# A change to a kernel

A Trainium2 kernel in Tile for eight cores. Each change is traced through the code before it is run; then its result is given, and at the end why.

## The inputs

From the reference program:

~~~python
kernel_name = 'mk_cond_resid_d4_seqx_r4_45e015'
~~~

The reference program's inputs, by name, type and shape, before any split over the cores:

~~~text
x: bfloat16 [2, 1024, 256]
cond_1024: bfloat16 [2, 256]
L0_cond_W_q: bfloat16 [256, 256]
L0_cond_b_q: bfloat16 [256]
L0_cond_W_kv: bfloat16 [256, 512]
L0_cond_b_kv: bfloat16 [512]
L0_cond_no_op_k: bfloat16 [1, 16, 1, 16]
L0_cond_no_op_v: bfloat16 [1, 16, 1, 16]
L0_cond_W_proj: bfloat16 [256, 256]
L0_cond_b_proj: bfloat16 [256]
L1_cond_router_w: bfloat16 [8, 256]
L1_cond_router_t_w: bfloat16 [8, 256]
L1_cond_router_bias: bfloat16 [8]
L1_cond_sw1: bfloat16 [512, 256]
L1_cond_sw3: bfloat16 [512, 256]
L1_cond_sw2: bfloat16 [256, 512]
L1_cond_rw1: bfloat16 [8, 128, 256]
L1_cond_rw2: bfloat16 [8, 256, 128]
L2_cond_weight_matrix: bfloat16 [512, 256]
L2_cond_W_proj: bfloat16 [256, 256]
L2_cond_b_proj: bfloat16 [256]
L3_cond_Wx: bfloat16 [256, 1024]
L3_cond_Wh: bfloat16 [256, 1024]
L3_cond_b: bfloat16 [1024]
~~~

## The kernel

This version passes the check below.

~~~python
import concourse.bass as bass
import concourse.tile as tile
from concourse import mybir
BF = mybir.dt.bfloat16
F32 = mybir.dt.float32
U32 = mybir.dt.uint32
AF = mybir.ActivationFunctionType
OP = mybir.AluOpType
NC = 8
S = 64
HALF = 2.0 ** -0.5
EARLY = 16
def input_shard_spec():
    return {}
class Front:
    def __init__(self, tc, ins, pl, condT, ident_bf, banks):
        self.tc, self.nc, self.ins, self.pool, self.tiles = tc, tc.nc, ins, pl, {}
        self.condT, self.ident_bf = condT, ident_bf
        self.banks, self.turn = banks, 0
    def tile(self, shape, dt, name):
        if name not in self.tiles:
            self.tiles[name] = self.pool.tile(shape, dt, name=name)
        return self.tiles[name]
    def ps(self, shape, dt=F32, bank=None):
        if bank is None:
            bank = self.turn % 6
            self.turn += 1
        n = 1
        for d in shape[1:]:
            n *= d
        t = self.banks[bank]
        t = t[0:shape[0], 0:n] if dt == F32 else t[0:shape[0], 0:(n + 1) // 2].bitcast(dt)
        if len(shape) == 2:
            return t
        return t.rearrange("p (a b) -> p a b", b=shape[2])
    def load(self, Wh, xin, t0):
        nc, ins = self.nc, self.ins
        def w(q, name, key, pat, **kw):
            ap = ins[key].rearrange(pat, **kw)
            t = self.tile(list(ap.shape), BF, name=name)
            q.dma_start(out=t[:], in_=ap)
            setattr(self, name, t)
        self.rows = self.tile([12, 128], BF, name="rows")
        self.crow = self.tile([2, 256], BF, name="crow")
        self.brow = self.tile([128, 1024], BF, name="brow")
        self.rb = self.tile([128, 8], BF, name="rb")
        nc.scalar.dma_start(out=self.crow[:], in_=ins["cond_1024"][:, :])
        self.load_x(xin, t0)
        r0 = 0
        self.col = {}
        for k, n, q in [("L0_cond_b_kv", 4, nc.scalar), ("L0_cond_no_op_k", 2, nc.scalar), ("L0_cond_no_op_v", 2, nc.gpsimd),
                        ("L0_cond_b_q", 2, nc.gpsimd), ("L0_cond_b_proj", 2, nc.gpsimd)]:
            ap = ins[k].rearrange("(m p) -> m p", p=128) if "_b_" in k else ins[k].rearrange("a (m h) b d -> (a m b) (h d)", m=2)
            q.dma_start(out=self.rows[r0:r0 + n, :], in_=ap)
            self.col[k] = r0
            r0 += n
        w(nc.scalar, "Wkv", "L0_cond_W_kv", "(m p) n -> p m n", p=128)
        w(nc.sync, "Wq", "L0_cond_W_q", "(m p) n -> p m n", p=128)
        w(nc.sync, "Wpr", "L0_cond_W_proj", "(m p) n -> p m n", p=128)
        w(nc.gpsimd, "rtw", "L1_cond_router_w", "e d -> e d")
        w(nc.gpsimd, "rttw", "L1_cond_router_t_w", "e d -> e d")
        w(nc.sync, "sw1", "L1_cond_sw1", "(a p) d -> p a d", p=128)
        w(nc.sync, "sw3", "L1_cond_sw3", "(a p) d -> p a d", p=128)
        w(nc.sync, "rw1", "L1_cond_rw1", "e p d -> p e d")
        nc.gpsimd.dma_start(out=self.rb[:], in_=ins["L1_cond_router_bias"].rearrange("(o e) -> o e", o=1).to_broadcast([128, 8]))
        w(nc.gpsimd, "lrow", "L2_cond_b_proj", "(m p) -> m p", p=128)
        nc.vector.memset(self.brow[:], 0.0)
        nc.gpsimd.dma_start(out=self.brow[0:1, :], in_=ins["L3_cond_b"].rearrange("(o e) -> o e", o=1))
        w(nc.sync, "sw2", "L1_cond_sw2", "(a p) h -> p a h", p=128)
        self.rw2 = self.tile([128, 8, 2, 128], BF, name="rw2")
        nc.sync.dma_start(out=self.rw2[:], in_=ins["L1_cond_rw2"].rearrange("e (a p) h -> p e a h", p=128))
        w(nc.sync, "Wp2", "L2_cond_W_proj", "(m p) n -> p m n", p=128)
        w(nc.sync, "Wm", "L2_cond_weight_matrix", "(m p) n -> p m n", p=128)
        w(nc.sync, "Wx", "L3_cond_Wx", "(m p) n -> p m n", p=128)
        nc.sync.dma_start(out=Wh[:], in_=ins["L3_cond_Wh"].rearrange("(m p) n -> p m n", p=128))
    def load_x(self, xin, t0):
        for b in range(2):
            self.nc.sync.dma_start(out=xin[S * b:S * b + S, :], in_=self.ins["x"][b, bass.ds(t0, S), :])
    def consts(self):
        nc = self.nc
        self.ident = ident = self.tile([128, 128], F32, name="ident")
        for t in (self.ident_bf, ident):
            nc.gpsimd.memset(t[:], 1.0)
            nc.gpsimd.affine_select(out=t[:], in_=t[:], pattern=[[-1, 128]], compare_op=OP.is_equal, fill=0.0, base=0, channel_multiplier=1)
        warm = self.tile([1, 2], F32, name="warm")
        nc.vector.memset(warm[:], 0.0)
        nc.scalar.activation(warm[:], warm[:], AF.Sigmoid)
        self.ones = self.tile([128, 128], BF, name="ones")
        nc.vector.memset(self.ones[:], 1.0)
        self.Kd = self.tile([128, 2, 2, 16], BF, name="Kd")
        self.Vd = self.tile([128, 2, 2, 16], BF, name="Vd")
        nc.vector.memset(self.Kd[:], 0.0)
        nc.vector.memset(self.Vd[:], 0.0)
    def consts2(self):
        nc = self.nc
        self.mask = mask = self.tile([128, 8], F32, name="mask")
        nc.gpsimd.memset(mask[:], 1.0)
        nc.gpsimd.affine_select(out=mask[:], in_=mask[:], pattern=[[-16, 8]], compare_op=OP.is_ge, fill=0.0, base=0, channel_multiplier=1)
        nc.gpsimd.affine_select(out=mask[:], in_=mask[:], pattern=[[16, 8]], compare_op=OP.is_ge, fill=0.0, base=15, channel_multiplier=-1)
        self.bsel = bsel = self.tile([2, 128], F32, name="bsel")
        nc.gpsimd.memset(bsel[:], 1.0)
        nc.gpsimd.affine_select(out=bsel[:], in_=bsel[:], pattern=[[1, 128]], compare_op=OP.is_ge, fill=0.0, base=0, channel_multiplier=-S)
        nc.gpsimd.affine_select(out=bsel[:], in_=bsel[:], pattern=[[-1, 128]], compare_op=OP.is_ge, fill=0.0, base=S - 1, channel_multiplier=S)
        self.iot = self.tile([128, 2, 8], F32, name="iot")
        nc.gpsimd.iota(self.iot[:], pattern=[[0, 2], [1, 8]], base=0, channel_multiplier=0, allow_small_or_imprecise_dtypes=True)
    def columns(self):
        nc, ib, condT = self.nc, self.ident_bf, self.condT
        ct = self.ps([128, 64], BF)
        for m in range(2):
            nc.tensor.transpose(ct[:, 24 + 2 * m:26 + 2 * m], self.crow[:, 128 * m:128 * m + 128], ib[0:2, 0:2])
        nc.tensor.transpose(ct[:, 0:12], self.rows[:], ib[0:12, 0:12])
        nc.vector.tensor_copy(condT[:], ct[:, 24:28].rearrange("p (m b) -> p m b", m=2))
        self.cols = self.tile([128, 12], F32, name="cols")
        nc.vector.tensor_copy(self.cols[:], ct[:, 0:12])
    def c(self, k, i, n=1):
        return self.cols[:, self.col[k] + i:self.col[k] + i + n]
    def keys(self):
        nc, condT = self.nc, self.condT
        kvp = self.ps([128, 4, 2])
        for j in range(4):
            for m in range(2):
                nc.tensor.matmul(kvp[:, j, :], lhsT=self.Wkv[:, m, 128 * j:128 * j + 128], rhs=condT[:, m, :], start=(m == 0), stop=(m == 1))
        kvd = self.tile([128, 4, 2], F32, name="kvd")
        off = self.tile([128, 4], F32, name="off")
        nc.vector.tensor_sub(off[:], self.c("L0_cond_b_kv", 0, 4), self.c("L0_cond_no_op_k", 0, 4))
        nc.vector.tensor_tensor(kvd[:], kvp[:], off[:].unsqueeze(2).to_broadcast([128, 4, 2]), OP.add)
        for m in range(2):
            nc.vector.tensor_tensor(self.Kd[:, :, m, 8 * m:8 * m + 8], self.mask[:].unsqueeze(1).to_broadcast([128, 2, 8]),
                                    kvd[:, m, :].unsqueeze(2).to_broadcast([128, 2, 8]), OP.mult)
        for m in range(2):
            nc.vector.tensor_tensor(self.Vd[:, :, m, 8 * m:8 * m + 8], self.mask[:].unsqueeze(1).to_broadcast([128, 2, 8]),
                                    kvd[:, 2 + m, :].unsqueeze(2).to_broadcast([128, 2, 8]), OP.mult)
        self.v0 = self.tile([128, 2], BF, name="v0")
        nc.vector.tensor_copy(self.v0[:], self.c("L0_cond_no_op_v", 0, 2))
    def values(self):
        nc = self.nc
        Wpr = self.Wpr
        self.PV = self.tile([16, 2, 256], BF, name="PV")
        pv = self.ps([16, 2, 256])
        for b in range(2):
            for m in range(2):
                nc.tensor.matmul(pv[:, b, :], lhsT=self.Vd[:, b, m, :], rhs=Wpr[:, m, :], start=(m == 0), stop=(m == 1))
        nc.vector.tensor_copy(self.PV[:], pv[:])
        oc = self.ps([128, 2])
        for j in range(2):
            for m in range(2):
                nc.tensor.matmul(oc[:, j:j + 1], lhsT=Wpr[:, m, 128 * j:128 * j + 128], rhs=self.v0[:, m:m + 1], start=(m == 0), stop=(m == 1))
        self.ocol = self.tile([128, 2], F32, name="ocol")
        nc.vector.tensor_tensor(self.ocol[:], oc[:], self.c("L0_cond_b_proj", 0, 2), OP.add)
    def utter(self):
        nc, condT = self.nc, self.condT
        up = self.ps([128, 2, 2])
        for j in range(2):
            for m in range(2):
                nc.tensor.matmul(up[:, j, :], lhsT=self.Wp2[:, m, 128 * j:128 * j + 128], rhs=condT[:, m, :], start=(m == 0), stop=(m == 1))
        lt = self.ps([128, 2], BF)
        nc.tensor.transpose(lt[:], self.lrow[:], self.ident_bf[0:2, 0:2])
        lcol = self.tile([128, 2], F32, name="lcol")
        nc.vector.tensor_copy(lcol[:], lt[:])
        u0 = self.tile([128, 2, 2], F32, name="u0")
        nc.vector.tensor_tensor(u0[:], up[:], lcol[:].unsqueeze(2).to_broadcast([128, 2, 2]), OP.add)
        ue = self.tile([128, 2, 2], F32, name="ue")
        nc.scalar.activation(ue[:], u0[:], AF.Erf, scale=HALF)
        self.uT = self.tile([128, 2, 2], BF, name="uT")
        nc.vector.scalar_tensor_tensor(self.uT[:], ue[:], 1.0, u0[:], OP.add, OP.mult)
    def utter2(self):
        nc = self.nc
        cu = self.ps([2, 256])
        for m in range(2):
            nc.tensor.matmul(cu[:], lhsT=self.uT[:, m, :], rhs=self.Wm[:, m, :], start=(m == 0), stop=(m == 1))
        self.cu = self.tile([2, 256], F32, name="cu")
        nc.vector.tensor_scalar(self.cu[:], cu[:], 0.5, None, OP.mult)
    def router_w(self):
        nc = self.nc
        self.sel8 = self.tile([8, 8, 128], BF, name="sel8")
        nc.gpsimd.tensor_copy(self.sel8[:], self.ident[0:8, 0:8].unsqueeze(2).to_broadcast([8, 8, 128]))
        rp = self.ps([128, 2, 16], BF)
        for m in range(2):
            nc.tensor.transpose(rp[:, m, 0:8], self.rtw[:, 128 * m:128 * m + 128], self.ident_bf[0:8, 0:8])
            nc.tensor.transpose(rp[:, m, 8:16], self.rttw[:, 128 * m:128 * m + 128], self.ident_bf[0:8, 0:8])
        self.rT = self.tile([128, 2, 8], F32, name="rT")
        rtT = self.tile([128, 2, 8], BF, name="rtT")
        nc.vector.tensor_copy(self.rT[:], rp[:, :, 0:8])
        nc.vector.tensor_copy(rtT[:], rp[:, :, 8:16])
        tp = self.ps([2, 8])
        for m in range(2):
            nc.tensor.matmul(tp[:], lhsT=self.condT[:, m, :], rhs=rtT[:, m, :], start=(m == 0), stop=(m == 1))
        self.tb = self.tile([2, 8], F32, name="tb")
        nc.vector.tensor_copy(self.tb[:], tp[:])
    def transposed(self, dst, blocks, eng):
        nc = self.nc
        p = self.ps([128, len(blocks), 128], BF)
        for i, blk in enumerate(blocks):
            nc.tensor.transpose(p[:, i, :], blk, self.ident_bf[:])
        if eng is nc.scalar:
            nc.scalar.copy(dst, p[:])
        else:
            eng.tensor_copy(dst, p[:])
    def fill(self, n, rhs):
        w = rhs.shape[-1]
        for _ in range(n):
            self.nc.tensor.matmul(self.junk[:, 8:8 + w], lhsT=self.ident_bf[:], rhs=rhs, start=True, stop=True, skip_group_check=True)
    def up_w(self):
        nc = self.nc
        self.s1T = self.tile([128, 8, 128], BF, name="s1T")
        self.s3T = self.tile([128, 8, 128], BF, name="s3T")
        self.transposed(self.s1T[:], [self.sw1[:, a, 128 * m:128 * m + 128] for a in range(4) for m in range(2)], nc.scalar)
        self.transposed(self.s3T[:], [self.sw3[:, a, 128 * m:128 * m + 128] for a in range(4) for m in range(2)], nc.vector)
    def up_w2(self):
        nc = self.nc
        self.r1T = self.tile([128, 16, 128], BF, name="r1T")
        for i in range(2):
            self.transposed(self.r1T[:, 8 * i:8 * i + 8], [self.rw1[:, e, 128 * m:128 * m + 128] for e in range(4 * i, 4 * i + 4) for m in range(2)],
                            nc.vector if i else nc.scalar)
    def down_s(self):
        nc = self.nc
        self.s2T = self.tile([128, 4, 256], BF, name="s2T")
        self.transposed(self.s2T[:].rearrange("p a (m d) -> p (a m) d", m=2), [self.sw2[:, m, 128 * a:128 * a + 128] for a in range(4) for m in range(2)], nc.scalar)
        self.r2T = self.tile([128, 8, 256], BF, name="r2T")
    def down_r(self, i):
        self.transposed(self.r2T[:, 4 * i:4 * i + 4, :].rearrange("h e (a d) -> h (e a) d", a=2),
                        [self.rw2[:, e, a, :] for e in range(4 * i, 4 * i + 4) for a in range(2)], self.nc.vector if i else self.nc.scalar)
    def run(self, xin, xz, x3t, first, xzs):
        nc, ib = self.nc, self.ident_bf
        def prep(f, *a):
            if first:
                f(*a)
        prep(self.columns)
        xp = self.ps([128, 2, 128], BF)
        for m in range(2):
            nc.tensor.transpose(xp[:, m, :], xin[:, 128 * m:128 * m + 128], ib[:])
        xTb = self.tile([128, 2, 128], BF, name="xTb")
        nc.vector.tensor_copy(xTb[:], xp[:])
        prep(self.keys)
        q = self.ps([128, 2, 128])
        for j in range(2):
            for m in range(2):
                nc.tensor.matmul(q[:, j, :], lhsT=self.Wq[:, m, 128 * j:128 * j + 128], rhs=xTb[:, m, :], start=(m == 0), stop=(m == 1))
        qT = self.tile([128, 2, 128], BF, name="qT")
        nc.scalar.activation(qT[:, 0, :], q[:, 0, :], AF.Identity, bias=self.c("L0_cond_b_q", 0))
        nc.vector.tensor_scalar(qT[:, 1, :], q[:, 1, :], self.c("L0_cond_b_q", 1), None, OP.add)
        sc = self.ps([16, 128])
        for b in range(2):
            for m in range(2):
                nc.tensor.matmul(sc[:, S * b:S * b + S], lhsT=self.Kd[:, b, m, :], rhs=qT[:, m, S * b:S * b + S], start=(m == 0), stop=(m == 1))
        w1 = self.tile([16, 128], BF, name="w1")
        nc.scalar.activation(w1[:], sc[:], AF.Sigmoid)
        prep(self.values)
        prep(self.router_w)
        prep(self.up_w)
        a = self.ps([128, 2, 128])
        for j in range(2):
            for b in range(2):
                nc.tensor.matmul(a[:, j, S * b:S * b + S], lhsT=self.PV[:, b, 128 * j:128 * j + 128], rhs=w1[:, S * b:S * b + S], start=True, stop=True)
        x1 = self.tile([128, 2, 128], F32, name="x1")
        x1b = self.tile([128, 2, 128], BF, name="x1b")
        for j in range(2):
            nc.vector.scalar_tensor_tensor(x1[:, j, :], a[:, j, :], self.ocol[:, j:j + 1], xTb[:, j, :], OP.add, OP.add)
        nc.scalar.copy(x1b[:], x1[:])
        lg = self.ps([128, 8])
        nc.tensor.matmul(lg[:], lhsT=self.bsel[:], rhs=self.tb[:], start=True, stop=False)
        for m in range(2):
            nc.tensor.matmul(lg[:], lhsT=x1[:, m, :], rhs=self.rT[:, m, :], start=False, stop=(m == 1))
        s = self.tile([128, 8], F32, name="s")
        nc.scalar.activation(s[:], lg[:], AF.Sigmoid)
        se = self.tile([128, 8], F32, name="se")
        nc.vector.tensor_add(se[:], s[:], self.rb[:])
        mx = self.tile([128, 8], F32, name="mx")
        ix = self.tile([128, 8], U32, name="ix")
        nc.vector.max(mx[:], se[:])
        nc.vector.max_index(ix[:], mx[:], se[:])
        ixf = self.tile([128, 2], F32, name="ixf")
        nc.vector.tensor_copy(ixf[:], ix[:, 0:2])
        oh = self.tile([128, 2, 8], F32, name="oh")
        nc.vector.tensor_tensor(oh[:], self.iot[:], ixf[:].unsqueeze(2).to_broadcast([128, 2, 8]), OP.is_equal)
        tk = self.tile([128, 8], F32, name="tk")
        nc.vector.tensor_add(tk[:], oh[:, 0, :], oh[:, 1, :])
        ssel = self.tile([128, 8], F32, name="ssel")
        den = self.tile([128, 4], F32, name="den")
        nc.vector.tensor_mul(ssel[:], s[:], tk[:])
        nc.vector.reduce_sum(den[:, 0:1], ssel[:], mybir.AxisListType.X)
        nc.vector.tensor_scalar(den[:, 1:2], den[:, 0:1], 1e-9, None, OP.add)
        nc.vector.tensor_scalar(den[:, 3:4], den[:, 0:1], 1e-9, None, OP.is_gt)
        nc.vector.reciprocal(den[:, 2:3], den[:, 1:2])
        g1 = self.tile([128, 8], F32, name="gl")
        gh = self.tile([128, 8], F32, name="gh")
        nc.vector.tensor_scalar(gh[:], tk[:], 0.5, None, OP.mult)
        nc.vector.scalar_tensor_tensor(g1[:], ssel[:], den[:, 2:3], gh[:], OP.mult, OP.subtract)
        comb = self.tile([128, 8], F32, name="comb")
        nc.vector.scalar_tensor_tensor(comb[:], g1[:], den[:, 3:4], gh[:], OP.mult, OP.add)
        prep(self.up_w2)
        u1, u3 = self.ps([128, 4, 128]), self.ps([128, 4, 128])
        for u, w in ((u1, "s1T"), (u3, "s3T")):
            for e in range(4):
                for m in range(2):
                    nc.tensor.matmul(u[:, e, :], lhsT=getattr(self, w)[:, 2 * e + m, :], rhs=x1b[:, m, :], start=(m == 0), stop=(m == 1))
        sg = self.tile([128, 4, 128], F32, name="sg")
        nc.scalar.activation(sg[:], u1[:], AF.Sigmoid)
        t1 = self.tile([128, 4, 128], F32, name="t1")
        nc.vector.tensor_mul(t1[:], sg[:], u1[:])
        hs = self.tile([128, 4, 128], BF, name="hs")
        nc.vector.tensor_mul(hs[:], t1[:], u3[:])
        prep(self.down_s)
        gs = []
        for i in range(2):
            r = self.ps([128, 4, 128])
            for e in range(4):
                for m in range(2):
                    nc.tensor.matmul(r[:, e, :], lhsT=self.r1T[:, 8 * i + 2 * e + m, :], rhs=x1b[:, m, :], start=(m == 0), stop=(m == 1))
            er = self.tile([128, 4, 128], F32, name=f"er{i}")
            nc.scalar.activation(er[:], r[:], AF.Erf, scale=HALF)
            g = self.tile([128, 4, 128], F32, name=f"g{i}")
            nc.vector.scalar_tensor_tensor(g[:], er[:], 1.0, r[:], OP.add, OP.mult)
            gs.append(g)
        cp = self.ps([8, 128])
        nc.tensor.transpose(cp[:], comb[:], self.ident[:])
        combT = self.tile([8, 128], BF, name="combT")
        nc.vector.tensor_scalar(combT[:], cp[:], 0.5, None, OP.mult)
        y = self.ps([128, 2, 128], bank=6)
        hr = self.tile([128, 8, 128], BF, name="hr")
        for i in range(2):
            cb = self.ps([128, 4, 128])
            for e in range(4):
                nc.tensor.matmul(cb[:, e, :], lhsT=self.sel8[:, 4 * i + e, :], rhs=combT[:], start=True, stop=True)
            nc.vector.tensor_mul(hr[:, 4 * i:4 * i + 4, :], gs[i][:], cb[:])
        for i in range(2):
            prep(self.down_r, i)
        for j in range(2):
            for e in range(4):
                nc.tensor.matmul(y[:, j, :], lhsT=self.s2T[:, e, 128 * j:128 * j + 128], rhs=hs[:, e, :], start=(e == 0), stop=False)
            for e in range(8):
                nc.tensor.matmul(y[:, j, :], lhsT=self.r2T[:, e, 128 * j:128 * j + 128], rhs=hr[:, e, :], start=False, stop=(e == 7))
        prep(self.utter)
        prep(self.utter2)
        prep(self.fill, 2, hr[:].rearrange("p m n -> p (m n)")[:, 0:480])
        x2 = self.tile([128, 2, 128], F32, name="x2")
        x2b = self.tile([128, 2, 128], BF, name="x2b")
        nc.vector.scalar_tensor_tensor(x2b[:], y[:], 1.0 / 3.0, x1[:], OP.mult, OP.add)
        nc.vector.scalar_tensor_tensor(x2[:], y[:], 1.0 / 3.0, x1[:], OP.mult, OP.add)
        y2 = self.ps([128, 2, 128], bank=3)
        for j in range(2):
            nc.tensor.matmul(y2[:, j, :], lhsT=self.cu[:, 128 * j:128 * j + 128], rhs=self.bsel[:], start=(j == 0), stop=False, skip_group_check=True)
        zs = [self.ps([128, 4, 128], bank=k) for k in (4, 6)]
        halves = [(1, 0), (3, 2)]
        for z, gates in zip(zs, halves):
            for i in range(8 // 2):
                j = 2 * gates[i // 2] + i % 2
                nc.tensor.matmul(z[:, i, :], lhsT=self.brow[:, 128 * j:128 * j + 128], rhs=self.ones[:], start=(i == 0), stop=False, skip_group_check=True)
        for m in range(2):
            for j in range(2):
                nc.tensor.matmul(y2[:, j, :], lhsT=self.Wm[:, 2 + m, 128 * j:128 * j + 128], rhs=x2b[:, m, :], start=False, stop=(m == 1), skip_group_check=True)
        prep(self.fill, 3, x2b[:].rearrange("p m n -> p (m n)"))
        x3 = self.tile([128, 2, 128], F32, name="x3")
        x3b = self.tile([128, 2, 128], BF, name="x3b")
        nc.vector.tensor_tensor(x3b[:], y2[:], x2[:], OP.add)
        nc.vector.tensor_tensor(x3[:], y2[:], x2[:], OP.add)
        for z, gates in zip(zs, halves):
            for i in range(4):
                j = 2 * gates[i // 2] + i % 2
                for m in range(2):
                    nc.tensor.matmul(z[:, i, :], lhsT=self.Wx[:, m, 128 * j:128 * j + 128], rhs=x3b[:, m, :], start=False, stop=(m == 1), skip_group_check=True)
        for n, d in [(EARLY, xzs), (S, xz)]:
            if d is None:
                continue
            dst = d.rearrange("p (t k b) -> p k b t", k=8, b=2)
            src = [z[:].rearrange("p k (b t) -> p k b t", b=2)[:, :, :, 0:n] for z in zs]
            nc.scalar.copy(dst[:, 0:4], src[0])
            nc.vector.tensor_copy(dst[:, 4:8], src[1])
        yt = self.ps([128, 256], bank=5)
        for j in range(2):
            nc.tensor.transpose(yt[:, 128 * j:128 * j + 128], x3[:, j, :], self.ident[:])
        nc.scalar.copy(x3t, yt[:])
        prep(self.fill, 3, x3b[:].rearrange("p m n -> p (m n)"))
def kernel(tc: tile.TileContext, ins: dict, outs: list) -> None:
    nc = tc.nc
    out = outs[0]
    pid = nc.partition_id()
    with tc.sbuf_pool(name="sb", bufs=1) as sb, tc.sbuf_pool(name="pl", bufs=1) as pl, tc.psum_pool(name="pz", bufs=1) as pz:
        zg = pz.tile([128, 512], F32, name="zg")
        Wh = sb.tile([128, 2, 1024], BF, name="Wh")
        ident_bf = sb.tile([128, 128], BF, name="ident_bf")
        condT = sb.tile([128, 2, 2], BF, name="condT")
        xza = sb.tile([128, S * 16], BF, name="xza")
        xzs = sb.tile([128, EARLY * 16], BF, name="xzs")
        Cs = sb.tile([128, 4], F32, name="Cs")
        x3a = sb.tile([128, 256], F32, name="x3a")
        xzb = sb.tile([128, 2 * S * 16], BF, name="xzb")
        x3b = sb.tile([128, 2 * 256], F32, name="x3b")
        exza = sb.tile([128, NC, S * 16], BF, name="exza")
        ex3a = sb.tile([128, NC, 256], F32, name="ex3a")
        exzb = sb.tile([128, NC, 2 * S * 16], BF, name="exzb")
        ex3b = sb.tile([128, NC, 512], F32, name="ex3b")
        lt = lstm_tiles(sb)
        banks = [pz.tile([128, 512], F32, name=f"bank{i}") for i in range(7)]
        fr = Front(tc, ins, pl, condT, ident_bf, banks)
        fr.junk = zg
        nc.vector.memset(zg[:, 0:8], 0.0)
        nc.vector.memset(Cs[:], 0.0)
        xin = sb.tile([128, 256], BF, name="xin")
        fr.consts()
        fr.load(Wh, xin, pid * S)
        fr.consts2()
        nc.gpsimd.memset(xzb[:], 0.0)
        nc.gpsimd.memset(x3b[:], 0.0)
        with tc.If(pid > 3):
            xi = pl.tile([128, 256], BF, name="xi")
            for q in range(2):
                fr.load_x(xi, pid * (2 * S) + q * S)
                fr.run(xi, xzb[:, S * 16 * q:S * 16 * (q + 1)], x3b[:, 256 * q:256 * q + 256], q == 0, None)
        fr.run(xin, xza[:], x3a[:], True, xzs[:])
        idle = sb.tile([128, 2 * S * 16], BF, name="idle")
        for _ in range(3):
            nc.gpsimd.tensor_copy(idle[:].rearrange("p (r f) -> p r f", r=2), xza[:].unsqueeze(1).to_broadcast([128, 2, S * 16]))
        xzg = sb.tile([128, S * 16], BF, name="xzg")
        nc.gpsimd.tensor_copy(xzg[:], idle[:, 0:S * 16])
        gather(tc, [(exza, xzg), (ex3a, x3a)])
        gather(tc, [(exzb, xzb), (ex3b, x3b)])
        with tc.If(pid == 0, preferred_fallthrough_block=True):
            lstm(tc, out, lt, banks, Wh, ident_bf, condT, zg, Cs, xzs, xza, x3a, exza, ex3a, exzb, ex3b)
def gather(tc, pairs):
    with tc.collective(replica_groups=[list(range(NC))], shared_outs=[d[:] for d, _ in pairs], sems=1) as cc:
        (recv,) = cc.sems
        n = 0
        for d, m in pairs:
            n += cc.remote_dma_broadcast_einops(d[:], m[:], remote_sem=recv, repeat="R p f -> S p R f")
        cc.wait_inc(recv, n, acquire=[d[:] for d, _ in pairs])
def lstm_tiles(sb):
    G = 2 * NC
    hist = sb.tile([128, 2, G, 2, S], BF, name="hist")
    Is = [sb.tile([128, 8], F32, name=f"ia{i}") for i in range(2)]
    Os = [sb.tile([128, 4], F32, name=f"os{i}") for i in range(2)]
    return hist, Is, Os, [sb.tile([128, 256], BF, name=f"ot{g}") for g in range(G)]
def lstm(tc, out, lt, banks, Wh, ident_bf, condT, zg, Cs, xzs, xza, x3a, exza, ex3a, exzb, ex3b):
    nc = tc.nc
    gate_cols = [256, 0, 768, 512]
    GE = "sem-ge"
    FL = 480
    G = 2 * NC
    def gate_in(g):
        if g < NC:
            return xza[:] if g == 0 else exza[:, g, :]
        c, q = divmod(g - NC, 2)
        return exzb[:, NC // 2 + c, S * 16 * q:S * 16 * (q + 1)]
    def resid(g):
        if g < NC:
            return x3a[:] if g == 0 else ex3a[:, g, :]
        c, q = divmod(g - NC, 2)
        return ex3b[:, NC // 2 + c, 256 * q:256 * q + 256]
    hist, Is, Os, ots = lt
    P, (Cp, FT, op) = banks[0:4], banks[4:7]
    for si, (T0, T1) in enumerate([(0, (G - 1) * S), ((G - 1) * S, G * S)]):
        sP, sA, sD, sX, sY, sO, sQ = [tc.alloc_semaphore(f"{n}{si}") for n in "PADXYOQ"]
        dn = {}
        n = T1 - T0
        nq = 0
        with tc.tile_critical(done=dn):
            def xz_mm(t):
                r, tt = divmod(T0 + t, S)
                zsrc = xzs[:] if T0 + t < EARLY else gate_in(r)
                for g in range(4):
                    o = 16 * tt + 4 * g
                    mm = nc.tensor.matmul(P[g][:, 0:4], lhsT=ident_bf[:], rhs=zsrc[:, o:o + 4], start=True, stop=False, skip_group_check=True)
                    if t:
                        mm.wait_op(sA, 3 * (t - 1) + 2, GE)
            def fill(w, wait=None):
                mm = nc.tensor.matmul(op[:, 0:w], lhsT=ident_bf[:], rhs=Wh[:, 0, 0:w], start=True, stop=True, skip_group_check=True)
                if wait:
                    mm.wait_op(sQ, wait, GE)
            xz_mm(0)
            fresh = False
            for t in range(n):
                T = T0 + t
                r, tt = divmod(T, S)
                h = condT if T == 0 else hist[:, :, (T - 1) // S, :, (T - 1) % S]
                for g in range(4):
                    for m in range(2):
                        for k in range(2):
                            c0 = gate_cols[g] + 128 * k
                            mm = nc.tensor.matmul(P[g][:, 2 * k:2 * k + 2], lhsT=Wh[:, m, c0:c0 + 128], rhs=h[:, m, :], start=False, stop=(m == 1), skip_group_check=True)
                            if t and g == 0 and m == 0 and k == 0:
                                mm.wait_op(sD, 2 * t, GE)
                    mm.then_inc(sP, 1)
                ob = r and tt == S // 2
                fill(FL, nq if fresh else None)
                fresh = False
                fill(FL)
                if not ob:
                    fill(FL)
                else:
                    opb = op[:, 0:128].bitcast(BF)
                    for m in range(2):
                        tr = nc.tensor.transpose(opb[:, 128 * m:128 * m + 128], hist[:, m, r - 1].rearrange("p b t -> p (b t)"), ident_bf[:])
                    tr.then_inc(sO, 1)
                if t + 1 < n:
                    xz_mm(t + 1)
                ia, os = Is[t % 2], Os[t % 2]
                nc.scalar.activation(FT[:, 0:4], P[0][:, 0:4], AF.Sigmoid).wait_op(sP, 4 * t + 1, GE).then_inc(sY, 1)
                nc.scalar.activation(ia[:, 0:8:2], P[1][:, 0:4], AF.Sigmoid).wait_op(sP, 4 * t + 2, GE).then_inc(sA, 1)
                nc.scalar.activation(zg[:, 1:8:2], P[2][:, 0:4], AF.Tanh).wait_op(sP, 4 * t + 3, GE).then_inc(sX, 1)
                nc.scalar.activation(os[:], P[3][:, 0:4], AF.Sigmoid).wait_op(sP, 4 * t + 4, GE).then_inc(sA, 1)
                nc.scalar.activation(FT[:, 4:8], Cp[:, 1:8:2], AF.Tanh).wait_op(sD, 2 * t + 1, GE).then_inc(sA, 1)
                nc.vector.tensor_mul(ia[:, 1:8:2], FT[:, 0:4], Cs[:]).wait_op(sY, 2 * t + 1, GE).then_inc(sX, 1)
                nc.vector.tensor_tensor_scan(Cp[:, 0:8], zg[:, 0:8], ia[:], 0.0, OP.mult, OP.add).wait_op(sX, 2 * t + 2, GE).then_inc(sD, 1)
                nc.vector.tensor_mul(hist[:, :, r, :, tt], os[:].rearrange("p (m b) -> p m b", m=2), FT[:, 4:8].rearrange("p (m b) -> p m b", m=2)).wait_op(sA, 3 * t + 3, GE).then_inc(sD, 1)
                nc.vector.tensor_copy(Cs[:], Cp[:, 1:8:2]).wait_op(sD, 2 * t + 1, GE).then_inc(sY, 1)
                if ob:
                    nq += 1
                    fresh = True
                    nc.vector.tensor_tensor(ots[r - 1][:], resid(r - 1), opb, OP.add).wait_op(sO, nq, GE).then_inc(sQ, 1)
            early = T0 == 0
            rr = range(0, G - 2) if early else [G - 2]
            dn[(sP, 4 * n)] = [ident_bf[:], Wh[:], exzb[:]] + ([condT[:], xzs[:], xza[:], exza[:]] if early else [])
            dn[(sA, 3 * n)] = [p[:] for p in P]
            dn[(sD, 2 * n)] = [hist[:], FT[:], zg[:], Is[0][:], Is[1][:], Os[0][:], Os[1][:]]
            dn[(sY, 2 * n)] = [Cs[:], Cp[:]]
            dn[(sX, 2 * n)] = []
            dn[(sO, nq)] = []
            dn[(sQ, nq)] = [op[:], ex3b[:]] + ([x3a[:], ex3a[:]] if early else []) + [ots[g][:] for g in rr]
        for g in rr:
            store(nc, out, ots[g], g)
    g = G - 1
    pt = P[0][:, 0:128].bitcast(BF)
    for m in range(2):
        nc.tensor.transpose(pt[:, 128 * m:128 * m + 128], hist[:, m, g].rearrange("p b t -> p (b t)"), ident_bf[:])
    nc.vector.tensor_tensor(ots[g][:], resid(g), pt, OP.add)
    store(nc, out, ots[g], g)
def store(nc, out, ot, g):
    for b in range(2):
        nc.sync.dma_start(out=out[b, S * g:S * g + S, :], in_=ot[S * b:S * b + S, :])
~~~

## The check

Each version is built for the chip and then run in the instruction-level simulator with its race detector on. The run must end, and the outputs must be finite and agree with the reference within bounds. A version can fail by a data race, a semaphore race, a deadlock, NaN or inf, wrong values, a read of memory that it has not written, or a refusal by the build. The simulator fills memory that was never written with NaN and refuses most reads of bytes that still belong to an earlier tile. Tile gives a tile its slot at its first write; tiles of one tag take their slots in the order in which the code first writes them, while other ready work may be reordered; a deadlock over slots is found when the kernel is built.

## Change 1, to the kernel above

~~~diff
--- before.py
+++ after.py
@@ -461,7 +461,7 @@
                     o = 16 * tt + 4 * g
                     mm = nc.tensor.matmul(P[g][:, 0:4], lhsT=ident_bf[:], rhs=zsrc[:, o:o + 4], start=True, stop=False, skip_group_check=True)
                     if t:
-                        mm.wait_op(sA, 3 * (t - 1) + 2, GE)
+                        mm.wait_op(sA, 6 * (t - 1) + 2, GE)
             def fill(w, wait=None):
                 mm = nc.tensor.matmul(op[:, 0:w], lhsT=ident_bf[:], rhs=Wh[:, 0, 0:w], start=True, stop=True, skip_group_check=True)
                 if wait:
@@ -472,18 +472,19 @@
                 T = T0 + t
                 r, tt = divmod(T, S)
                 h = condT if T == 0 else hist[:, :, (T - 1) // S, :, (T - 1) % S]
-                for g in range(4):
-                    for m in range(2):
-                        for k in range(2):
-                            c0 = gate_cols[g] + 128 * k
-                            mm = nc.tensor.matmul(P[g][:, 2 * k:2 * k + 2], lhsT=Wh[:, m, c0:c0 + 128], rhs=h[:, m, :], start=False, stop=(m == 1), skip_group_check=True)
-                            if t and g == 0 and m == 0 and k == 0:
-                                mm.wait_op(sD, 2 * t, GE)
-                    mm.then_inc(sP, 1)
+                first = [True, True]
+                for g, m in ((0, 0), (1, 0), (0, 1), (1, 1), (2, 0), (2, 1), (3, 0), (3, 1)):
+                    for k in range(2):
+                        c0 = gate_cols[g] + 128 * k
+                        mm = nc.tensor.matmul(P[g][:, 2 * k:2 * k + 2], lhsT=Wh[:, m, c0:c0 + 128], rhs=h[:, m, :], start=False, stop=(m == 1), skip_group_check=True)
+                        if t and first[m]:
+                            mm.wait_op(sD, 3 * (t - 1) + 2 + m, GE)
+                        first[m] = False
+                    if m == 1:
+                        mm.then_inc(sP, 1)
                 ob = r and tt == S // 2
                 fill(FL, nq if fresh else None)
                 fresh = False
-                fill(FL)
                 if not ob:
                     fill(FL)
                 else:
@@ -498,11 +499,16 @@
                 nc.scalar.activation(ia[:, 0:8:2], P[1][:, 0:4], AF.Sigmoid).wait_op(sP, 4 * t + 2, GE).then_inc(sA, 1)
                 nc.scalar.activation(zg[:, 1:8:2], P[2][:, 0:4], AF.Tanh).wait_op(sP, 4 * t + 3, GE).then_inc(sX, 1)
                 nc.scalar.activation(os[:], P[3][:, 0:4], AF.Sigmoid).wait_op(sP, 4 * t + 4, GE).then_inc(sA, 1)
-                nc.scalar.activation(FT[:, 4:8], Cp[:, 1:8:2], AF.Tanh).wait_op(sD, 2 * t + 1, GE).then_inc(sA, 1)
+                for j in range(4):
+                    th = nc.scalar.activation(FT[:, 4 + j:5 + j], zg[:, 2 * j + 1:2 * j + 2], AF.Tanh, scale=ia[:, 2 * j:2 * j + 1], bias=ia[:, 2 * j + 1:2 * j + 2])
+                    if j == 0:
+                        th.wait_op(sX, 2 * t + 2, GE)
+                    th.then_inc(sA, 1)
                 nc.vector.tensor_mul(ia[:, 1:8:2], FT[:, 0:4], Cs[:]).wait_op(sY, 2 * t + 1, GE).then_inc(sX, 1)
                 nc.vector.tensor_tensor_scan(Cp[:, 0:8], zg[:, 0:8], ia[:], 0.0, OP.mult, OP.add).wait_op(sX, 2 * t + 2, GE).then_inc(sD, 1)
-                nc.vector.tensor_mul(hist[:, :, r, :, tt], os[:].rearrange("p (m b) -> p m b", m=2), FT[:, 4:8].rearrange("p (m b) -> p m b", m=2)).wait_op(sA, 3 * t + 3, GE).then_inc(sD, 1)
-                nc.vector.tensor_copy(Cs[:], Cp[:, 1:8:2]).wait_op(sD, 2 * t + 1, GE).then_inc(sY, 1)
+                for m in range(2):
+                    nc.vector.tensor_mul(hist[:, m, r, :, tt], os[:, 2 * m:2 * m + 2], FT[:, 4 + 2 * m:6 + 2 * m]).wait_op(sA, 6 * t + 4 + 2 * m, GE).then_inc(sD, 1)
+                nc.vector.tensor_copy(Cs[:], Cp[:, 1:8:2]).wait_op(sD, 3 * t + 1, GE).then_inc(sY, 1)
                 if ob:
                     nq += 1
                     fresh = True
@@ -510,8 +516,8 @@
             early = T0 == 0
             rr = range(0, G - 2) if early else [G - 2]
             dn[(sP, 4 * n)] = [ident_bf[:], Wh[:], exzb[:]] + ([condT[:], xzs[:], xza[:], exza[:]] if early else [])
-            dn[(sA, 3 * n)] = [p[:] for p in P]
-            dn[(sD, 2 * n)] = [hist[:], FT[:], zg[:], Is[0][:], Is[1][:], Os[0][:], Os[1][:]]
+            dn[(sA, 6 * n)] = [p[:] for p in P]
+            dn[(sD, 3 * n)] = [hist[:], FT[:], zg[:], Is[0][:], Is[1][:], Os[0][:], Os[1][:]]
             dn[(sY, 2 * n)] = [Cs[:], Cp[:]]
             dn[(sX, 2 * n)] = []
             dn[(sO, nq)] = []
~~~

### Trace

1. The diff, hunk by hunk.
- `xz_mm`: the `sA` wait becomes `6 * (t - 1) + 2`; banks `P[0..3]`.
- Gate matmuls: new (g, m) order; two `sD` waits; `sP` on `m == 1`; `hist`, `P[g]`.
- One `fill(FL)` on bank `op` is removed.
- ScalarE: one Tanh from `Cp` becomes four from `zg`, with `scale` and `bias` from `ia`, into `FT[:, 4:8]`; waits `sX`, increments `sA`.
- VectorE: the `hist` multiply is split by m; the `Cs` copy waits `3 * t + 1`.
- `dn`: `sA` at `6 * n`, `sD` at `3 * n`.

2. Counts per trip t.
- `sA`, ScalarE only: `ia` sigmoid 6t+1, `os` sigmoid 6t+2, Tanh j gives 6t+3+j. Total 6n.
- `sD`, VectorE only: scan 3t+1, `hist` m=0 3t+2, m=1 3t+3. Total 3n.
- `sP`: the `m == 1` pairs come in the order g = 0, 1, 2, 3, so 4t+1+g still marks bank g. The Trainium skill, "TensorE: Matmul & The Clock Gate", states that matmuls start and end in program order, so the increment covers the earlier writes to the bank.
- `sX` and `sY` give 2 per trip, unchanged.
- With n = 960 the totals are 5760 and 2880; with n = 64, 384 and 192. Both agree with `dn`. The unchanged `sP` reaches 3840; the Trainium skill does not say what a semaphore's largest value is, so 5760 is an open point.

3. Can a wait never be met? Trip 0: Tanh j=0 waits `sX >= 2`, given by the `zg` Tanh (waits `sP >= 3`) and the `ia` odd multiply (waits `sY >= 1`, the first sigmoid). The `hist` multiplies wait `sA >= 4` and `>= 6`, that is j=1 and j=3, which write `FT[:, 5]` and `FT[:, 7]`. Trip 1 matmuls wait `sD >= 2` and `>= 3`. Trip 959: 2876 and 2877, with `sA` waits 5758 and 5760. Every wait is met by an instruction earlier in the chain; no cycle forms.

4. Can a wait be met by other increments? `sA` and `sD` each have one producer. `sX >= 2t+2` needs both producers unless the `zg` Tanh of t+1 comes early. That Tanh stands behind Tanh j=0 of trip t on ScalarE and waits `sP >= 4t+7`, behind `sD >= 3t+3`. The multiply of t+1 stands behind the scan. The new waiter sees exactly the two intended increments.

5. Values. `zg` holds 0 in even columns and the gate g in odd ones; `ia` holds i in even columns and f·c in odd ones. The scan yields state·0 + i, then i·g + f·c. The new Tanh computes func(scale·in + bias) = tanh(i·g + f·c), the same quantity. Operands: fp32 [128, 1] SBUF pointers, PSUM input, 4-byte PSUM write; all legal. Column 2m+b of `os` and column 4+2m+b of `FT` match `hist[:, m, r, :, tt]`, shape [128, 2]. Each gate has its own bank, so the interleave of g=0 and g=1 disturbs no written-bits; the one `start=True` per bank is in `xz_mm`.

6. Scalars of the new Tanh. `bias` (`ia` odd, VectorE) and `zg` odd are covered by `sX >= 2t+2`. `scale` (`ia` even) is written on ScalarE by the sigmoid issued before the `zg` Tanh, whose completion increment is part of that count. The ScalarE queue is first-in first-out and the scan's read of `ia` even rests on this chain too.

7. `xz_mm(t+1)` waits `sA >= 6t+2`, the `os` sigmoid, the last reader of `P[0..3]` in trip t. That is the intended point. The removed fill is the second one, which carried no wait; the `sQ` wait stays on the first. In an `ob` trip its neighbours become the first fill and the transposes into `op`, all TensorE, in order.

8. Bank `zg`. Does the new read overlap another engine? ScalarE: Tanh j=0..3 read `zg[:, 1]`, `[:, 3]`, `[:, 5]`, `[:, 7]`, released by `th.wait_op(sX, 2 * t + 2, GE)`. VectorE: `tensor_tensor_scan(Cp[:, 0:8], zg[:, 0:8], ...)` is released by `.wait_op(sX, 2 * t + 2, GE)`. At t=0 both start at `sX == 2`, on all 128 partitions of one bank. The old Tanh read `Cp` only after `sD >= 2t+1`, the end of the scan; that wait is gone, and no new Tanh waits on `sD`. The Trainium skill, "PSUM — Partial Sum Buffer", states that two engines on one bank and quadrant at once collide, a ScalarE read with a VectorE read included, on the same or on disjoint columns. Nothing orders this pair in any trip.

9. Bank `FT`, same trip. The m=0 multiply reads `FT[:, 4:6]` on VectorE once `sA >= 6t+4`, after j=1. ScalarE then still has j=2 and j=3 to run, writing `FT[:, 6]` and `FT[:, 7]` in the same bank, with no wait on `sD`. At t=0 the read is released at `sA == 4` while the writes giving 5 and 6 follow directly. The columns are disjoint, the bank and quadrants are shared: a write against a read from two engines, inside `tile_critical`, where only the written waits apply. The old single Tanh finished all four columns before the multiply was released.

10. Bank `FT`, across trips. The earlier read of `FT[:, 0:4]` precedes Tanh j=0 through `sX`. The sigmoid of t+1 writes `FT[:, 0:4]` after `sP >= 4(t+1)+1`, which comes from pair (0, 1), the first m=1 matmul, waiting `sD >= 3t+3`. So both `hist` multiplies are done before it. Tanh j of t+1 stands later still, which protects columns 4 to 7.

11. Remaining places. `hist[:, 0]` of step t is read by matmuls waiting 3t+2 while VectorE writes `hist[:, 1]`: other SBUF bytes. The `zg` write of t+1 follows `sP >= 4t+7`, after the scan and `sA >= 6t+6`. `Cp` is now touched by VectorE alone, with `sD >= 3t+1` before the copy. `Cs` keeps its `sY` chain. The `ob` transposes read `hist[:, m, r - 1]`, written 32 steps earlier. For `dn`, `sD == 3n` follows `sA >= 6n`, so it covers the last ScalarE reads of `zg` and `Is`.

12. Weighing. Counts, values and operands hold, so deadlock, wrong arithmetic and refusal have no support in the printed lines. Two unordered cross-engine PSUM pairs appear in trip 0: first the two reads of bank `zg` (step 8), then the ScalarE writes against the VectorE read in bank `FT` (step 9). Both lack an ordering on every schedule. The doubt is whether the detector judges by bank for reads and disjoint columns. The forecast is a data race in the form of a PSUM bank conflict in the first LSTM step on core 0.

Verdict before the run: it fails with a data race (chance of passing: 20 in 100).

### Result

The version failed with a data race.

~~~text
concourse.bass_interp.WorkerRaceCondition: Worker process crashed during simulation: 1 (exit code 1)
Worker 1 raised bass_rust.PsumBankConflict: PSUM bank conflict (core 0): Activation READ(zg_110) and the earlier DVE READ(zg_110) both use PSUM bank 0, partitions 0-31, and nothing orders them: the earlier instruction is DVE instruction #61 and engine Activation is only synchronized with DVE instructions through #60. Two engines may not access one 2048-byte PSUM bank within the same 32-partition quadrant at the same time, reads included and whether or not their bytes overlap (here partitions 0-127 on DVE and 0-127 on Activation): the bank is one single-ported RAM per partition and the hardware [cut]
Prior Instruction I-1043 : DVE TensorScalarPtr wait:S[X0]>=2 out=[dt.float32@bank4_149_set:[[512, 128], [1, 8]]] in=[dt.float32@zg_110_set:[[512, 128], [1, 8]], 0, dt.float32@ia0_125_set:[[8, 128], [1, 8]]] op0=AluOpType.mult reverse0=False op1=AluOpType.add reverse1=False apply_transpose=False is_tensor_scalar_addr=False is_scalar_tensor_tensor=True is_tensor_tensor_scan=True negate_second_output=False  update:S[D0]++1 layer=timed_kernel
Current Instruction I-1038 : ACT Activation wait:S[X0]>=2 out=[dt.float32@bank5_150_set+4:[[512, 128], [1, 1]]] in=[dt.float32@zg_110_set+1:[[512, 128], [1, 1]], dt.float32@ia0_125_set+1:[[8, 128], [1, 1]], dt.float32@ia0_125_set:[[8, 128], [1, 1]], 0] func=ActivationFunctionType.Tanh  update:S[A0]++1 layer=timed_kernel
Prior Instruction Traceback:
File "kernel.py", line 419, in kernel
lstm(tc, out, lt, banks, Wh, ident_bf, condT, zg, Cs, xzs, xza, x3a, exza, ex3a, exzb, ex3b)
~~~

## Trying a fix

Step 8 found this fault: the scan (I-1043, DVE #61) and the first new Tanh (I-1038) both read PSUM tile zg at X0>=2. The message is cut. Step 9's FT pair needs the same cure: move both small operands to SBUF, keeping the Tanh independent of the scan.

~~~diff
--- before.py
+++ after.py
@@ -377,5 +377,6 @@
     pid = nc.partition_id()
     with tc.sbuf_pool(name="sb", bufs=1) as sb, tc.sbuf_pool(name="pl", bufs=1) as pl, tc.psum_pool(name="pz", bufs=1) as pz:
-        zg = pz.tile([128, 512], F32, name="zg")
+        junk = pz.tile([128, 512], F32, name="junk")
+        zg = sb.tile([128, 8], F32, name="zg")
         Wh = sb.tile([128, 2, 1024], BF, name="Wh")
         ident_bf = sb.tile([128, 128], BF, name="ident_bf")
@@ -394,5 +395,5 @@
         banks = [pz.tile([128, 512], F32, name=f"bank{i}") for i in range(7)]
         fr = Front(tc, ins, pl, condT, ident_bf, banks)
-        fr.junk = zg
+        fr.junk = junk
         nc.vector.memset(zg[:, 0:8], 0.0)
         nc.vector.memset(Cs[:], 0.0)
@@ -430,5 +431,5 @@
     Is = [sb.tile([128, 8], F32, name=f"ia{i}") for i in range(2)]
     Os = [sb.tile([128, 4], F32, name=f"os{i}") for i in range(2)]
-    return hist, Is, Os, [sb.tile([128, 256], BF, name=f"ot{g}") for g in range(G)]
+    return hist, Is, Os, sb.tile([128, 8], F32, name="FT"), [sb.tile([128, 256], BF, name=f"ot{g}") for g in range(G)]
 def lstm(tc, out, lt, banks, Wh, ident_bf, condT, zg, Cs, xzs, xza, x3a, exza, ex3a, exzb, ex3b):
     nc = tc.nc
@@ -447,6 +448,6 @@
         c, q = divmod(g - NC, 2)
         return ex3b[:, NC // 2 + c, 256 * q:256 * q + 256]
-    hist, Is, Os, ots = lt
-    P, (Cp, FT, op) = banks[0:4], banks[4:7]
+    hist, Is, Os, FT, ots = lt
+    P, Cp, op = banks[0:4], banks[4], banks[6]
     for si, (T0, T1) in enumerate([(0, (G - 1) * S), ((G - 1) * S, G * S)]):
         sP, sA, sD, sX, sY, sO, sQ = [tc.alloc_semaphore(f"{n}{si}") for n in "PADXYOQ"]
~~~

The paired zg reads become SBUF reads, and the FT multiply reads columns apart from those still being written. Cp is then touched by VectorE alone inside the loop. PSUM still holds eight banks, SBUF gains two eight-column tiles, and the semaphore counts stay. The remaining risk is a fault hidden behind the first one, such as same-engine ordering of the Tanh's scale operand, which the sX chain appears to cover. Chance of passing: 86 in 100.

The patched version passed the check.

The run confirms that the build and the race detector accept the patched version; on a chip it was not run. The patch cures the fault: the Tanh and the scan still share one release, with no wait added, and their shared operand lies in SBUF. It gives up no overlap and no part of the change. The `FT` hunk was not tested alone, so the run does not prove that it was needed.

## Why change 1 failed

The rule, stated by the message and by the Trainium skill, "PSUM — Partial Sum Buffer": two engines may not use one bank and quadrant at once, reads included. That page reports a collision error and mostly wrong read data on trn2, so the pair can spoil a run on a chip as well. Before the change, the cell Tanh read `Cp` after `sD >= 2 * t + 1`, and ScalarE touched `zg` only in the write that increments `sX`.

The trace in hindsight. Step 8 decided it. One slip in step 11: "written 32 steps earlier"; the transposes run at T = 64r + 32 and the last column of block r - 1 is written at T = 64r - 1, 33 steps earlier. The result settles half of step 12's doubt: reads are judged by bank, and the message says overlap of bytes does not matter; step 9's pair was not reported by any run. Step 2's open point, 5760 on `sA`, is accepted by the simulator in the patched version, which says nothing of the chip. Step 6 rested on ScalarE queue order, and the patched version passes with that order unchanged.

To carry over. When a change inside `tile_critical` adds, splits or moves an access to a PSUM bank that another engine also uses, list each engine's accesses to that bank and quadrant with their waits. `zg` already had a ScalarE writer and a VectorE reader; the new ScalarE read was the access with no order. Two instructions on different engines that wait for the same semaphore value are not ordered with each other by that wait, and in one bank and quadrant they need an order even if both only read.
